# Graph layer with edge messages, attention mixing and expert feed-forward

A Trainium2 kernel in raw Bass, and a series of changes to it. Each change is traced through the code, then its result is given.

The kernel is one hand-synchronised block in which each engine runs its own instruction stream and counting semaphores order every hand-over. In the edge-filter phase, each of `STEPS` steps handles four columns of 128 edges. The tensor engine forms their second-layer products in PSUM banks 3 to 6, the scalar and vector engines move them into a ring of record slots `ST`, and the GPSIMD queue scatters the slots to DRAM. The records are later read back in `GROUPS` groups, turned into messages, summed per receiving block by one-hot matmuls and added into `acc` at offsets loaded from `goff`. Last, the expert weights are split into high and low parts in two alternating halves, and the tensor engine multiplies each expert by all `NB` node tiles.

## The inputs

The reference program's inputs, by name, type and shape:

~~~text
x: float32 [1250, 512]
src: int32 [40000]
dst: int32 [40000]
edge_attr_20: float32 [40000, 20]
edge_attr_3: float32 [40000, 3]
edge_weight: float32 [40000]
L0_gnn_W_in2f_s: float32 [128, 128]
L0_gnn_W_in2f_v: float32 [128, 128]
L0_gnn_Wf1: float32 [20, 128]
L0_gnn_bf1: float32 [128]
L0_gnn_Wf2: float32 [128, 768]
L0_gnn_bf2: float32 [768]
L0_gnn_W1_s: float32 [256, 128]
L0_gnn_W1_v: float32 [256, 128]
L0_gnn_W2_s: float32 [128, 128]
L0_gnn_W2_v: float32 [128, 128]
L0_mix_Wq: float32 [512, 512]
L0_mix_Wk: float32 [512, 512]
L0_mix_Wv: float32 [512, 512]
L0_mix_Wo: float32 [512, 512]
L0_mix_bo: float32 [512]
L0_ffn_Ins_tk: float32 [1, 16, 512]
L0_ffn_gate_w: float32 [512, 8]
L0_ffn_expert_w: float32 [8, 512, 512]
L0_ffn_expert_b: float32 [8, 512]
L0_ffn_gamma_w: float32 [8, 512]
L0_ffn_beta_w: float32 [8, 512, 512]
L0_ffn_rmod_w: float32 [512, 8]
~~~

## The kernel

This version passes the check below. Parts that the changes do not touch are left out, as marked.

~~~python
from contextlib import ExitStack
import numpy as np
import concourse.bass as bass
from concourse import mybir
F32 = mybir.dt.float32
F32R = mybir.dt.float32r
BF16 = mybir.dt.bfloat16
I32 = mybir.dt.int32
ALU = mybir.AluOpType
ACT = mybir.ActivationFunctionType
AX_X = mybir.AxisListType.X
ds = bass.ds
P = 128
GROUP = 512
TPQ = GROUP // P
QPI = 4
STEP = 4
RING = 4
EPS = 1e-5
def upto(i, per, j):
    return i * per + (j + 1)
def whole(i, s, n):
    return i * (QPI * n) + (s + 1) * n
def real(count):
    return not isinstance(count, int) or count >= 1
def gps_layer(nc, x, src, dst, edge_attr_20, edge_attr_3, edge_weight, W_in2f_s, W_in2f_v, Wf1, bf1, Wf2, bf2,
              W1_s, W1_v, W2_s, W2_v, Wq, Wk, Wv, Wo, bo, Ins_tk, gate_w, expert_w, expert_b, gamma_w, beta_w,
              rmod_w, out):
    N, D = x.shape
    E, R = edge_attr_20.shape
    C = W_in2f_s.shape[0]
    KD = D // P
    NB = 10
    NT = N // NB
    HEADS, DH = 8, 64
    X8, OUT = expert_w.shape[0], expert_w.shape[2]
    NI = Ins_tk.shape[1]
    GROUPS = (E + NB * (GROUP - 1)) // GROUP
    GROUPS = -(-GROUPS // QPI) * QPI
    NCOL = GROUPS * TPQ
    FULL = E // P
    REM = E - FULL * P
    RC1 = FULL + 1
    SPARE = NCOL - FULL
    REC = 4 * C + 8
    COLS = RING * STEP
    STEPS = -(-RC1 // STEP)
    LOOPED = STEPS * STEP
    MSG = 8 * C
    Y0 = float(1.0 / np.sqrt(4.0 * np.pi))
    assert NB * NT == N and NT <= P and C == P and RC1 <= LOOPED <= NCOL and REM % 32 == 0 and OUT == D
    rec_dram = nc.dram_tensor("edge_records", [NCOL * P, REC], F32, kind="Internal").ap()
    tab_dram = nc.dram_tensor("node_table", [N, 4 * C], F32, kind="Internal").ap()
    ctx = ExitStack()
    with ctx:
        def sb(name, shape, dt=F32):
            return ctx.enter_context(nc.sbuf_tensor(name, shape, dt))
        def sem(name):
            return ctx.enter_context(nc.semaphore(name))
        def sems(name, n):
            return [sem(f"{name}{k}") for k in range(n)]
        PS = ctx.enter_context(nc.psum_tensor("PS", [P, 8, 512], F32))
        X = sb("X", [P, NB, D])
# ... lines 64 to 99 left out
        WE_SLOTS = 3
# ... lines 101 to 103 left out
        RR = sb("RR", [P, r2_words + r1_words])
        R2, R1 = RR[:, 0:r2_words], RR[:, r2_words:r2_words + r1_words]
        at = [0]
        def r2(words):
            a = at[0]
            at[0] += words
            assert at[0] <= r2_words
            return R2[:, a:a + words]
# ... lines 112 to 133 left out
        def rounded(name, word, shape, base=r1_base):
            return nc.alloc_sbuf_tensor_at(name, shape, F32R, offset=base + 4 * word)
        fT = rounded("fT", fT_at, [P, 2, 512], r2_base)
        class Carve:
            def __init__(self, start=0):
                self.at = start
            def __call__(self, words):
                a = self.at
                self.at += words
                assert self.at <= r1_words, self.at
                return R1[:, a:a + words]
        c1 = Carve()
        wqkv = c1(3 * KD * D).rearrange("p (w k n) -> p w k n", w=3, k=KD)
        KN = c1(NB * D).rearrange("p (t n) -> p t n", t=NB)
        VN = c1(NB * D).rearrange("p (t n) -> p t n", t=NB)
        QT = c1(KD * NB * NT).rearrange("p (t k n) -> p t k n", t=NB, k=KD)
        wo = c1(KD * D).rearrange("p (k n) -> p k n", k=KD)
        c1_late = c1.at
        XN = c1(2 * D).rearrange("p (s n) -> p s n", s=2)
        XT = c1(2 * KD * NT).rearrange("p (s k n) -> p s k n", s=2, k=KD)
        TAB = c1(2 * D).rearrange("p (s n) -> p s n", s=2)
        QW = c1(D)
        wsv = c1(2 * C).rearrange("p (w n) -> p w n", w=2)
        MO = wqkv[:, 0, :, :]
# ... lines 158 to 160 left out
        ZW, ZPAD = 96, 104
# ... lines 162 to 176 left out
        ST = c2(COLS * REC).rearrange("p (s r) -> p s r", r=REC)
# ... lines 178 to 185 left out
        RBS, GBS, MBS, OHS, PSS = 6, 5, 2, 3, 4
        GROWS, MROWS = 5, 7
        c3 = [r2_words + acc_at]
        def below(words):
            c3[0] -= words
            assert c3[0] >= 0
            return RR[:, c3[0]:c3[0] + words]
        GB = below(GBS * TPQ * GROWS * C).rearrange("p (s t k n) -> p s t k n", s=GBS, t=TPQ, k=GROWS)
        RB = below(RBS * TPQ * REC).rearrange("p (s t r) -> p s t r", s=RBS, t=TPQ)
        OH = below(OHS * TPQ * P).rearrange("p (s t n) -> p s t n", s=OHS, t=TPQ)
        MB = below(MBS * TPQ * MROWS * C).rearrange("p (s t k n) -> p s t k n", s=MBS, t=TPQ, k=MROWS)
        c4 = Carve()
        AT = c4(2 * 8 * P).rearrange("p (s k n) -> p s k n", s=2, k=8)
        S1 = c4(2 * 4 * P).rearrange("p (s k n) -> p s k n", s=2, k=4)
        sz = c4(2 * P).rearrange("p (s n) -> p s n", s=2)
        XF = c4(2 * D).rearrange("p (s n) -> p s n", s=2)
# ... lines 202 to 293 left out
        comb_ready, combT_psum, combT_ready, bias_psum = (sem("combine_ready"), sem("combineT_psum"),
                                                          sem("combineT_ready"), sem("expert_bias_psum"))
        eo_psum, eo_used = sem("expert_psum"), sem("expert_used")
        bias_added = sem("expert_bias_added")
        o_out = sem("output_stored")
        block = ctx.enter_context(nc.Block())
        row_parts = (slice(0, NT // 16 * 16), slice(NT // 16 * 16, NT))
        quads = [(t, min(4, NB - t)) for t in range(0, NB, 4)]
        XF_SPREAD = NB - 3
        def xf_bank(t):
            return 7 if t < XF_SPREAD else (0, 1, 7)[t - XF_SPREAD]
        MO_STEP = 1
        MI_STEP = MO_STEP + KD
        GAM_STEP = MI_STEP + 1
        Y_STEP = GAM_STEP + 1
        BETA_STEP = Y_STEP + KD * NB
        BETA_PER = 2
        BB_STEP = BETA_STEP + X8 * KD // BETA_PER
        ZERO_STEP = BB_STEP + 1
        GOFF_STEP = GAM_STEP + 3
        ZERO_PARTS = 10
        assert ZERO_STEP + ZERO_PARTS <= STEPS
        ACT_COLS = 2
        DVE_COLS = STEP - ACT_COLS
        def landed(c):
            return 16 * STEP * len(range(c, STEPS, RING))
        def exists(i, c):
            return not isinstance(i, int) or RING * i + c < STEPS
        def columns_of(i, c):
            first = (i * RING + c) * STEP
            return slice(first, first + STEP) if isinstance(i, int) else ds(first, STEP)
        @block.sync
        def _(sp):
            xv = x.rearrange("(t p) d -> p t d", p=NT)
            for ts, s in zip((slice(0, 2), slice(2, NB)), x_in):
                for rows in row_parts:
                    sp.dma_start(X[rows, ts, :], xv[rows, ts, :]).then_inc(s, 16)
            sp.dma_start(wsv[:, 0, :], W_in2f_s).then_inc(wsv_in, 16)
            sp.dma_start(wsv[:, 1, :], W_in2f_v).then_inc(wsv_in, 16)
# ... lines 333 to 372 left out
            sp.wait_ge(onehot, NCOL)
            sp.wait_ge(d_ready, GROUPS)
            sp.wait_ge(pc_ready, NCOL)
            sp.wait_ge(b_ready, GROUPS)
            sp.wait_ge(summed, NCOL)
            for e in range(X8):
                if e >= WE_SLOTS:
                    sp.wait_ge(we_split_l, e - WE_SLOTS + 1)
                sp.dma_start(we[:, e % WE_SLOTS], expert_w[e].rearrange("(k p) n -> p k n", p=P))\
                    .then_inc(we_in[e % WE_SLOTS], 16)
# ... lines 383 to 390 left out
        def _(pool):
            steps = [0]
            def step(ins):
                steps[0] += 1
                ins.then_inc(pool_step, 1)
                pool.wait_ge(pool_step, steps[0])
            g = nc.gpsimd
            g.memset(srci[:, :], 0)
            g.memset(dsti[:, :], 0)
            g.memset(rraw[:, :, :], 1.0).then_inc(edge_zero, 1)
            pool.wait_ge(edge_zero, 1)
            g.dma_start(rraw[:, 0:FULL, :], edge_attr_3[0:P * FULL, :].rearrange("(p c) i -> p c i", p=P))\
                .then_inc(edge_in, 16)
# ... lines 404 to 414 left out
            g.iota(iota_f[:, :], pattern=[[1, P]], base=0, channel_multiplier=0,
                   allow_small_or_imprecise_dtypes=True).then_inc(consts, 1)
            g.memset(meta[:, :, :], 0.0)
            g.memset(rcut[:, :], 0.0)
# ... lines 419 to 423 left out
            g.iota(kd[:, :], pattern=[[P, SPARE]], base=-REM, channel_multiplier=1,
                   allow_small_or_imprecise_dtypes=True)
            g.iota(goff[:, :], pattern=[[1, GROUPS]], base=0, channel_multiplier=0).then_inc(consts, 1)
            pool.wait_ge(edge_zero, 2)
            g.dma_start(rcut[:, 0:FULL], edge_weight[0:P * FULL].rearrange("(p c) -> p c", p=P)).then_inc(rcut_in, 16)
            g.dma_start(rcut[0:REM, FULL:RC1], edge_weight.rearrange("(n o) -> n o", o=1)[P * FULL:E, :])\
# ... lines 430 to 435 left out
            g.dma_start(wf1[32:32 + R, :], Wf1).then_inc(wf_in, 16)
            pool.wait_ge(b2_parts, 1)
            for k in range(3):
                g.dma_start(b2s[k:k + 1, :, :].rearrange("p k n -> p (k n)"), b2p[k][k:k + 1, :])\
                    .then_inc(b2_placed, 16)
            pool.wait_ge(v_psum, 1)
            g.dma_start(Fe[:, 0:FULL, :], edge_attr_20[0:P * FULL, :].rearrange("(p c) r -> p c r", p=P))\
                .then_inc(f_in, 16)
            g.dma_start(Fe[0:REM, FULL, :], edge_attr_20[P * FULL:E, :]).then_inc(f_in, 16)
            pool.wait_ge(places_ready, 1)
            g.memset(empty, 0.0).then_inc(empty_ready, 1)
            pool.wait_ge(empty_ready, 1)
            for c in range(LOOPED, NCOL):
                g.indirect_dma_start(out=rec_dram, out_offset=bass.IndirectOffsetOnAxis(ap=posi[:, c:c + 1], axis=0),
                                     in_=empty, in_offset=None).then_inc(empty_scattered, 16)
            def scatter(i, c):
                for j in range(c * STEP, (c + 1) * STEP):
                    if j % STEP < ACT_COLS:
                        pool.wait_ge(w_act, (i * RING + c) * ACT_COLS + j % STEP + 1)
                    else:
                        pool.wait_ge(w_dve, (i * RING + c) * DVE_COLS + j % STEP - ACT_COLS + 1)
                    pool.wait_ge(staged, upto(i, RING, c))
                    pool.sem_inc(indirect_turn, 1)
                    place = bass.IndirectOffsetOnAxis(ap=idxst[:, j:j + 1], axis=0)
                    g.indirect_dma_start(out=rec_dram, out_offset=place,
                                         in_=ST[:, j, :], in_offset=None).then_inc(scattered[c], 16)
            for m in range(STEPS):
                scatter(m // RING, m % RING)
            for q in range(GROUPS):
                pool.wait_ge(rec_in[q % RBS], 16 * (q // RBS + 1))
                if q >= GBS:
                    pool.wait_ge(pc_ready, (q - GBS + 1) * TPQ)
                    pool.wait_ge(summed, (q - GBS + 1) * TPQ)
                pool.sem_inc(indirect_turn, 1)
                for t in range(TPQ):
                    idx = RB[:, q % RBS, t, 4 * C + 4:4 * C + 5].bitcast(I32)
# ... lines 472 to 474 left out
            for t in range(NB):
                r, w = rstd[0:NT, t:t + 1], newton[0:NT, t:t + 1]
                pool.wait_ge(std2_ready, t + 1)
                step(g.tensor_tensor(w, r, r, ALU.mult))
                step(g.tensor_tensor(w, w, var_eps[0:NT, t:t + 1], ALU.mult))
                step(g.tensor_scalar(w, w, -0.5, 1.5, ALU.mult, ALU.add))
                g.tensor_tensor(r, r, w, ALU.mult).then_inc(rstd2_ready, 1)
                if t % 2 == 0:
                    pool.wait_ge(rstd2_ready, t + 1)
                    if t >= 2:
                        pool.wait_ge(xfT_psum, t - 1)
                    g.tensor_scalar(XF[0:NT, 0, :], X[0:NT, t, :], aggr[0:NT, t, 0:1], r, ALU.subtract, ALU.mult)\
                        .then_inc(xf_even, 1)
        @block.scalar
        def _(act):
            a = nc.scalar
            def std_of(ts, part):
                act.wait_ge(var_ready, part + 1)
                a.activation(rstd[0:NT, ts], var_eps[0:NT, ts], ACT.Sqrt).then_inc(std_ready, 1)
            def evac_xT(t):
                act.wait_ge(xT_psum, t + 1)
                if t >= 2:
                    act.wait_ge(v_psum, t - 1)
                a.activation(XT[:, t % 2, :, :].rearrange("p k n -> p (k n)"), PS[:, t % 2, 0:KD * NT], ACT.Copy)\
                    .then_inc(xT_ready, 1)
# ... lines 500 to 505 left out
            for t in range(NB):
# ... lines 507 to 517 left out
                act.wait_ge(v_psum, t + 1)
                a.activation(VN[0:NT, t, :], PS[0:NT, 5, :], ACT.Copy).then_inc(v_ready, 1)
                act.wait_ge(qT_psum, t + 1)
                a.activation(QT[:, t, :, :].rearrange("p k n -> p (k n)"), PS[:, 6, 0:KD * NT], ACT.Copy)\
# ... lines 522 to 529 left out
            act.wait_ge(wf_in, 64)
            a.activation(wf1_high[:, :], wf1[:, :], ACT.Copy).then_inc(wf2_h, 1)
            a.activation(wf2_high[:, :, :], wf2[:, :, :], ACT.Copy).then_inc(wf2_h, 1)
            act.wait_ge(b2_psum, 1)
            a.activation(b2_rows, PS[:, 3, :], ACT.Copy).then_inc(b2_ready, 1)
            def radial(i, c):
                m = i * RING + c
                act.wait_ge(f_used, m + 1)
                if real(m - 1):
                    act.wait_ge(z_psum, m - 1)
                a.activation(fT[:, c % 2, :], PS[:, 0, :], ACT.Copy).then_inc(fT_ready, 1)
            def log_part(i, c):
                m = i * RING + c
                h = c % 2
                act.wait_ge(z_psum, m + 1)
                if real(m - 1):
                    act.wait_ge(h_ready, m - 1)
                a.activation(tz[:, h, :], PS[:, 1 + h, :], ACT.Abs).then_inc(log_stage, 1)
                act.wait_ge(log_stage, m * 3 + 1)
                a.activation(tz[:, h, :], tz[:, h, :], ACT.Exp, scale=-1.0).then_inc(log_stage, 1)
                act.wait_ge(log_stage, m * 3 + 2)
                a.activation(tz[:, h, :], tz[:, h, :], ACT.Ln, bias=half[:, 0:1], scale=0.5).then_inc(log_stage, 1)
            def high(i, c):
                m = i * RING + c
                act.wait_ge(h_ready, m + 1)
                if real((m - 1) * STEP):
                    act.wait_ge(w_psum, (m - 1) * STEP)
                a.activation(h_high[:, c % 2, :], hT[:, c % 2, :], ACT.Copy).then_inc(hh_ready, 1)
            def column(i, c, j):
                m = i * RING + c
                act.wait_ge(w_psum, m * STEP + j + 1)
                act.wait_ge(staged, m + 1)
                a.activation(ST[:, c * STEP + j, 0:4 * C], PS[:, 3 + j, :], ACT.Copy).then_inc(w_act, 1)
            def filters(i, c):
                if exists(i, c + 1):
                    high(i, c + 1)
                column(i, c, 0)
                if exists(i, c + 3):
                    log_part(i, c + 3)
                column(i, c, 1)
                if exists(i, c + 4):
                    radial(i, c + 4)
            radial(0, 0)
            radial(0, 1)
            log_part(0, 0)
            radial(0, 2)
            log_part(0, 1)
            radial(0, 3)
            log_part(0, 2)
            high(0, 0)
            for m in range(STEPS):
                filters(m // RING, m % RING)
            def direction_products(q):
                act.wait_ge(g_ready, q + 1)
                for t in range(TPQ):
                    if q >= MBS:
                        act.wait_ge(summed, (q - MBS) * TPQ + t + 1)
                    for k in range(3):
                        last = a.activation(MB[:, q % MBS, t, k:k + 5:4, :], GB[:, q % GBS, t, 0:k + 3:k + 2, :],
                                            ACT.Copy, scale=RB[:, q % RBS, t, 4 * C + k:4 * C + k + 1])
                    last.then_inc(pc_ready, 1)
            for q in range(GROUPS):
                direction_products(q)
            def evac_sums(t):
# ... lines 594 to 600 left out
            def ssp_part(t):
# ... lines 602 to 606 left out
                a.activation(S1[:, h, 1:4, 0:NT], PS[:, 4 * h + 2, NT:4 * NT].rearrange("p (k n) -> p k n", n=NT),
                             ACT.Copy).then_inc(v1_ready, 1)
                act.wait_ge(s_abs, 2 * t + 1)
                a.activation(sz[:, h, 0:NT], sz[:, h, 0:NT], ACT.Exp, scale=-1.0).then_inc(s_abs, 1)
                act.wait_ge(s_abs, 2 * t + 2)
                a.activation(sz[:, h, 0:NT], sz[:, h, 0:NT], ACT.Ln, bias=half[:, 0:1], scale=0.5).then_inc(s_ln, 1)
            def split_high(e):
                act.wait_ge(we_in[e % WE_SLOTS], 16 * (e // WE_SLOTS + 1))
                if e >= 2:
                    act.wait_ge(eo_psum, (e - 1) * NB)
                a.activation(we_high[:, e % 2, :, :], we[:, e % WE_SLOTS, :, :], ACT.Copy).then_inc(we_split_h, 1)
            def inverse_std(t):
                act.wait_ge(var2_ready, t + 1)
                a.activation(rstd[0:NT, t:t + 1], var_eps[0:NT, t:t + 1], ACT.Ln).then_inc(std2_step, 1)
                act.wait_ge(std2_step, t + 1)
                a.activation(rstd[0:NT, t:t + 1], rstd[0:NT, t:t + 1], ACT.Exp, scale=-0.5).then_inc(std2_ready, 1)
            def xT_high_part(t):
                act.wait_ge(xfT_psum, t + 1)
                a.activation(xT_high[:, :, t * NT:(t + 1) * NT],
                             PS[:, xf_bank(t), 0:KD * NT].rearrange("p (k n) -> p k n", k=KD),
                             ACT.Copy).then_inc(xT_h, 1)
            act.wait_ge(summed, NCOL)
            a.activation(gate_high[:, :, :], gate[:, :, :], ACT.Copy).then_inc(gate_h, 1)
            evac_sums(0)
            for t in range(NB + 4):
# ... lines 632 to 641 left out
            for q, (t0, n) in enumerate(quads):
                act.wait_ge(logitT_psum, q + 1)
                a.activation(comb_t[0:X8, t0:t0 + n, :], PS[0:X8, 3 + q, 0:n * NT].rearrange("p (t n) -> p t n", t=n),
                             ACT.Copy).then_inc(logitT_ready, 1)
            act.wait_ge(shift_ready, 1)
            a.activation(prob[0:NT], prob[0:NT], ACT.Exp).then_inc(prob_exp, 1)
            split_high(1)
            for q, (t0, n) in enumerate(quads):
                act.wait_ge(combT_psum, q + 1)
                a.activation(comb_t[0:X8, t0:t0 + n, :],
                             PS[0:X8, (0, 1, 3)[q], 0:n * NT].rearrange("p (t n) -> p t n", t=n),
                             ACT.Copy).then_inc(combT_ready, 1)
            for e in range(2, X8):
                split_high(e)
        @block.vector
        def _(dve):
            v = nc.vector
            steps = [0]
            def step(ins):
                steps[0] += 1
                ins.then_inc(dve_step, 1)
                dve.wait_ge(dve_step, steps[0])
            def statistics(ts, part):
                dve.wait_ge(x_in[part], 32)
                for t in ts:
                    last = v.bn_stats(stats[0:NT, t, :], X[0:NT, t, :])
# ... lines 668 to 673 left out
                step(v.tensor_copy(mean[0:NT, cols], aggr[0:NT, cols, 0]))
            def inverse_root(ts, part):
                cols = slice(ts[0], ts[-1] + 1)
                dve.wait_ge(std_ready, part + 1)
                step(v.reciprocal(rstd[0:NT, cols], rstd[0:NT, cols]))
            def normal(t):
                if t >= 2:
                    dve.wait_ge(xT_psum, t - 1)
                v.tensor_scalar(XN[0:NT, t % 2, :], X[0:NT, t, :], mean[0:NT, t:t + 1], rstd[0:NT, t:t + 1],
                                ALU.subtract, ALU.mult).then_inc(xn_ready, 1)
# ... lines 684 to 724 left out
            def count_block(t):
                step(v.tensor_scalar(tA, bkt, float(t), None, ALU.is_equal))
                step(v.tensor_tensor_scan(tB, ones[:, 0:RC1], tA, 0.0, ALU.mult, ALU.add))
                v.tensor_copy(cnt[:, t:t + 1], tB[:, RC1 - 1:RC1]).then_inc(counts_ready, 1)
                step(v.tensor_tensor(tA, tA, tB, ALU.mult))
                step(v.tensor_tensor(rnk, rnk, tA, ALU.add))
# ... lines 731 to 745 left out
            def add_base(b):
                step(v.tensor_scalar(tA, bkt, float(b), off[:, b:b + 1], ALU.is_equal, ALU.mult))
                step(v.tensor_tensor(rnk, rnk, tA, ALU.add))
# ... lines 749 to 756 left out
            def shift(bank, dst, mx, psum_ready, t, signal):
                dve.wait_ge(psum_ready, t + 1)
                src3 = PS[0:NT, bank, :].rearrange("p (h d) -> p h d", h=HEADS)
                step(v.reduce_max(mx[0:NT, :], src3, AX_X))
                v.tensor_tensor(dst.rearrange("p (h d) -> p h d", h=HEADS), src3,
                                mx[0:NT, :].unsqueeze(2).to_broadcast([NT, HEADS, DH]), ALU.subtract)\
                    .then_inc(signal, 1)
            def normalise(dst, sm, exp_ready, t, signal):
                dve.wait_ge(exp_ready, t + 1)
                d3 = dst.rearrange("p (h d) -> p h d", h=HEADS)
                step(v.reduce_sum(sm[0:NT, :], d3, AX_X))
                step(v.reciprocal(sm[0:NT, :], sm[0:NT, :]))
                v.tensor_tensor(d3, d3, sm[0:NT, :].unsqueeze(2).to_broadcast([NT, HEADS, DH]), ALU.mult)\
                    .then_inc(signal, 1)
# ... lines 771 to 808 left out
            def stage_f(i, c):
                m = i * RING + c
                if real(m - 1):
                    dve.wait_ge(f_used, m - 1)
                v.tensor_copy(Fst[:, c % 2, :, 0:R].bitcast(F32R), Fe[:, columns_of(i, c), :]).then_inc(f_high, 1)
            def stage_f_low(i, c):
                m = i * RING + c
                dve.wait_ge(f_high, m + 1)
                v.tensor_tensor(Fst[:, c % 2, :, 32:32 + R], Fe[:, columns_of(i, c), :], Fst[:, c % 2, :, 0:R],
                                ALU.subtract).then_inc(f_staged, 1)
            def stage(i, c):
                cols = columns_of(i, c)
                if real(i):
                    dve.wait_ge(scattered[c], i * (16 * STEP))
                v.tensor_copy(ST[:, c * STEP:(c + 1) * STEP, 4 * C:REC], meta[:, cols, :])
                v.tensor_copy(idxst[:, c * STEP:(c + 1) * STEP], posi[:, cols]).then_inc(staged, 1)
            def hidden(i, c):
                m = i * RING + c
                h = c % 2
                dve.wait_ge(log_stage, m * 3 + 3)
                if real(m - 1):
                    dve.wait_ge(hh_ready, m - 1)
                    dve.wait_ge(hl_ready, m - 1)
                v.scalar_tensor_tensor(hT[:, h, :], PS[:, 1 + h, :], 0.0, tz[:, h, :], ALU.max, ALU.add)\
                    .then_inc(h_ready, 1)
            def low(i, c):
                m = i * RING + c
                h = c % 2
                dve.wait_ge(hh_ready, m + 1)
                if real((m - 1) * STEP):
                    dve.wait_ge(w_psum, (m - 1) * STEP)
                v.tensor_tensor(h_low[:, h, :], hT[:, h, :], h_high[:, h, :].bitcast(F32), ALU.subtract)\
                    .then_inc(hl_ready, 1)
            def column(i, c, j):
                m = i * RING + c
                dve.wait_ge(w_psum, m * STEP + j + 1)
                v.tensor_tensor(ST[:, c * STEP + j, 0:4 * C], PS[:, 3 + j, :], b2_rows, ALU.add)\
                    .then_inc(w_dve, 1)
            def context_bias(k):
                dve.wait_ge(mo_psum, k + 1)
                if k == 0:
                    dve.wait_ge(bo_in, 16)
                v.scalar_tensor_tensor(MO[:, k, :], bo_b, 1.0 / HEADS, PS[:, 7, :], ALU.mult, ALU.add).then_inc(mo_ready, 1)
# ... lines 852 to 860 left out
            def router_rows():
                dve.wait_ge(gam_psum, 1)
                v.tensor_copy(gam8, PS[:, 7, 0:X8])
                v.tensor_copy(rgam, PS[:, 7, 8:8 + X8])
                v.tensor_copy(gcol[0:X8, :], PS[0:X8, 7, 16:17]).then_inc(gam_read, 1)
            def add_mix(t):
                dve.wait_ge(y_psum, t + 1)
                v.tensor_tensor(X[0:NT, t, :], X[0:NT, t, :], PS[0:NT, 7, :], ALU.add).then_inc(mix_added, 1)
            def expert_rows():
                dve.wait_ge(beta_used, X8)
                v.scalar_tensor_tensor(bb[0:X8, :], be_row, gcol[0:X8, :], PS[0:X8, 7, :], ALU.mult, ALU.add)\
                    .then_inc(router_ready, 1)
                dve.wait_ge(router_ready, 1)
            def group_offsets():
                step(v.tensor_copy(tA[:, 0:GROUPS], goff[:, :]))
                step(v.tensor_scalar(tB[:, 0:GROUPS], tA[:, 0:GROUPS], endg[:, 0:1], None, ALU.is_ge))
                for b in range(1, NB - 1):
                    step(v.scalar_tensor_tensor(tB[:, 0:GROUPS], tA[:, 0:GROUPS], endg[:, b:b + 1], tB[:, 0:GROUPS],
                                                ALU.is_ge, ALU.add))
                step(v.tensor_scalar(goff[:, :], tB[:, 0:GROUPS], float(MSG), None, ALU.mult))
            def zero_sums(n):
                words = NB * MSG // ZERO_PARTS
                v.memset(acc[:, n * words:(n + 1) * words], 0.0).then_inc(acc_zero, 1)
            def filters(m):
                i, c = divmod(m, RING)
                if MO_STEP < m <= MO_STEP + KD:
                    context_bias(m - MO_STEP - 1)
                elif m == MI_STEP + 1:
                    router_parts()
                elif m == GAM_STEP + 1:
                    router_rows()
                elif Y_STEP + KD <= m <= Y_STEP + KD * NB and (m - Y_STEP) % KD == 0:
                    add_mix((m - Y_STEP) // KD - 1)
                elif m == GOFF_STEP:
                    group_offsets()
                elif m == BB_STEP:
                    expert_rows()
                elif ZERO_STEP <= m < ZERO_STEP + ZERO_PARTS:
                    zero_sums(m - ZERO_STEP)
                stage(i, c)
                if exists(i, c + 2):
                    hidden(i, c + 2)
                if exists(i, c + 1):
                    low(i, c + 1)
                if exists(i, c + 5):
                    stage_f(i, c + 5)
                column(i, c, 2)
                if exists(i, c + 5):
                    stage_f_low(i, c + 5)
                column(i, c, 3)
            dve.wait_ge(f_in, 32)
            stage_f(0, 0)
            stage_f(0, 1)
            stage_f_low(0, 0)
            stage_f_low(0, 1)
            stage_f(0, 2)
            stage_f_low(0, 2)
            dve.wait_ge(wf2_h, 2)
            v.tensor_tensor(wf1_low[:, :], wf1[:, :], wf1_high[:, :].bitcast(F32), ALU.subtract).then_inc(wf2_l, 1)
            stage_f(0, 3)
            stage_f_low(0, 3)
            v.tensor_tensor(wf2_low[:, :, :], wf2[:, :, :], wf2_high[:, :, :].bitcast(F32), ALU.subtract)\
                .then_inc(wf2_l, 1)
            hidden(0, 0)
# ... lines 925 to 938 left out
            def onehot_of(q, t):
                if q >= OHS and t == 0:
                    dve.wait_ge(summed, (q - OHS + 1) * TPQ)
                rec = RB[:, q % RBS, t, 4 * C:REC]
                v.tensor_scalar(OH[:, q % OHS, t, 0:NT], iota_f[:, 0:NT], rec[:, 3:4], rec[:, 5:6], ALU.is_equal,
                                ALU.mult).then_inc(onehot, 1)
            def dot_first(q):
                p = MB[:, q % MBS]
                dve.wait_ge(pc_ready, (q + 1) * TPQ)
                v.tensor_tensor(p[:, :, 4, :], p[:, :, 4, :], p[:, :, 5, :], ALU.add).then_inc(dot_sum, 1)
            def dot_second(q):
                p = MB[:, q % MBS]
                dve.wait_ge(dot_sum, 2 * q + 1)
                v.tensor_tensor(p[:, :, 4, :], p[:, :, 4, :], p[:, :, 6, :], ALU.add).then_inc(dot_sum, 1)
            def message_d(q):
                vec = GB[:, q % GBS, :, 2:5, :]
                v.tensor_tensor(vec, vec, RB[:, q % RBS, :, 2 * C:3 * C].unsqueeze(2).to_broadcast([P, TPQ, 3, C]),
                                ALU.mult).then_inc(d_ready, 1)
            def message_b(q):
                m = MB[:, q % MBS]
                dve.wait_ge(dot_sum, 2 * q + 2)
                if q >= MBS:
                    dve.wait_ge(summed, (q - MBS + 1) * TPQ)
                v.tensor_tensor(m[:, :, 3, :], m[:, :, 4, :], RB[:, q % RBS, :, 3 * C:4 * C], ALU.mult).then_inc(b_ready, 1)
            def flush(q):
                word = dve.value_load(goff[0:1, q:q + 1], min_val=0, max_val=(NB - 1) * MSG)
                dve.wait_ge(summed, (q + 1) * TPQ)
                if q:
                    dve.wait_ge(flushed, q)
                dst_ap = acc[0:NT, ds(word, MSG)]
                b = 2 * (q % PSS)
                v.tensor_tensor(dst_ap, dst_ap, PS[0:NT, b:b + 2, :].rearrange("p b n -> p (b n)"), ALU.add)\
                    .then_inc(flushed, 1)
            for c in range(RING):
                dve.wait_ge(scattered[c], landed(c))
# ... lines 974 to 995 left out
            def activate(t):
                dve.wait_ge(s_ln, t + 1)
                dve.wait_ge(v1_ready, t + 1)
                v.scalar_tensor_tensor(S1[:, t % 2, 0, 0:NT], PS[:, 4 * (t % 2) + 2, 0:NT], 0.0, sz[:, t % 2, 0:NT],
                                       ALU.max, ALU.add).then_inc(s_ready, 1)
            def add_gnn(t):
                gnn = PS[0:NT, 3, :]
# ... lines 1003 to 1010 left out
            def normal2_odd(t):
                dve.wait_ge(rstd2_ready, t + 1)
                if t >= 2:
                    dve.wait_ge(xfT_psum, t - 1)
                v.tensor_scalar(XF[0:NT, 1, :], X[0:NT, t, :], aggr[0:NT, t, 0:1], rstd[0:NT, t:t + 1], ALU.subtract,
                                ALU.mult).then_inc(xf_odd, 1)
            def xT_low_part(t):
                dve.wait_ge(xT_h, t + 1)
                v.tensor_tensor(xT_low[:, :, t * NT:(t + 1) * NT],
                                PS[:, xf_bank(t), 0:KD * NT].rearrange("p (k n) -> p k n", k=KD),
                                xT_high[:, :, t * NT:(t + 1) * NT].bitcast(F32), ALU.subtract).then_inc(xT_l, 1)
            def split_low(e):
                dve.wait_ge(we_split_h, e + 1)
                if e >= 2:
                    dve.wait_ge(eo_psum, (e - 1) * NB)
                v.tensor_tensor(we_low[:, e % 2, :, :], we[:, e % WE_SLOTS, :, :], we_high[:, e % 2, :, :].bitcast(F32),
                                ALU.subtract).then_inc(we_split_l, 1)
            dve.wait_ge(gate_h, 1)
            v.tensor_tensor(gate_low[:, :, :], gate[:, :, :], gate_high[:, :, :].bitcast(F32), ALU.subtract)\
# ... lines 1030 to 1066 left out
            for e in range(X8):
                for t in range(NB):
                    n = e * NB + t
                    dve.wait_ge(eo_psum, n + 1)
                    if e == 2:
                        dve.wait_ge(bias_added, t + 1)
# ... lines 1073 to 1085 left out
        def _(pe):
# ... lines 1087 to 1098 left out
            for t in range(NB):
# ... lines 1100 to 1125 left out
                if t == 4:
                    pe.wait_ge(counts_ready, NB)
                    te.matmul(PS[:, 7, 0:NB], ltri[:, :], cnt, start=True, stop=True)
                    te.matmul(PS[:, 7, NB:2 * NB], ones[:, 0:P], cnt, start=True, stop=True).then_inc(counts_psum, 1)
            pe.wait_ge(counts_read, 1)
            pe.wait_ge(k_norm, NB)
# ... lines 1132 to 1137 left out
            def context_wo(k):
                if k == 0:
                    pe.wait_ge(wo_in, 16)
                    pe.wait_ge(ctx_ready, 2)
                else:
                    pe.wait_ge(mo_ready, k)
                te.matmul(PS[:, 7, :], ctxT[:, k, :], wo[:, k, :], start=True, stop=True).then_inc(mo_psum, 1)
            def router_inputs():
                pe.wait_ge(mo_ready, KD)
# ... lines 1147 to 1189 left out
            def layer1(i, c):
                m = i * RING + c
                pe.wait_ge(fT_ready, m + 1)
                if real(m - 1):
                    pe.wait_ge(h_ready, m - 1)
                te.matmul(PS[:, 1 + c % 2, :], wf1_high[:, :], fT[:, c % 2, :], start=True, stop=False)
                te.matmul(PS[:, 1 + c % 2, :], wf1_low[:, :], fT[:, c % 2, :], start=False, stop=True)\
                    .then_inc(z_psum, 1)
            pe.wait_ge(b2_placed, 48)
            b2_parts3 = b2s[:, :, :].rearrange("p k n -> p (k n)")
            te.matmul(PS[:, 3, :], ones3[:, :], b2_parts3, start=True, stop=True).then_inc(b2_psum, 1)
            transposes(0, 0)
            transposes(0, 1)
            pe.wait_ge(wf2_l, 1)
            layer1(0, 0)
            transposes(0, 2)
            layer1(0, 1)
            transposes(0, 3)
            layer1(0, 2)
            pe.wait_ge(b2_ready, 1)
            pe.wait_ge(wf2_l, 2)
            def layer2(i, c, j):
                m = i * RING + c
                if j == 0:
                    pe.wait_ge(hl_ready, m + 1)
                if real(m) and j < ACT_COLS:
                    pe.wait_ge(w_act, (m - 1) * ACT_COLS + j + 1)
                elif real(m):
                    pe.wait_ge(w_dve, (m - 1) * DVE_COLS + j - ACT_COLS + 1)
                edges = slice(j * P, (j + 1) * P)
                if j < ACT_COLS:
                    te.matmul(PS[:, 3 + j, :], ones3[:, :], b2_parts3, start=True, stop=False)
                for part, weights in ((h_high, wf2_high), (h_high, wf2_low), (h_low, wf2_high)):
                    last = te.matmul(PS[:, 3 + j, :], part[:, c % 2, edges],
                                     weights[:, :, :].rearrange("p k n -> p (k n)"),
                                     start=(j >= ACT_COLS and weights is wf2_high and part is h_high), stop=part is h_low)
                last.then_inc(w_psum, 1)
            def filters(m):
                i, c = divmod(m, RING)
                layer2(i, c, 0)
                if exists(i, c + 3):
                    layer1(i, c + 3)
                layer2(i, c, 1)
                if exists(i, c + 4):
                    transposes(i, c + 4)
                layer2(i, c, 2)
                layer2(i, c, 3)
                if MO_STEP <= m < MO_STEP + KD:
                    context_wo(m - MO_STEP)
                elif m == MI_STEP:
                    router_inputs()
                elif m == GAM_STEP:
                    router_gamma()
                elif Y_STEP <= m < BETA_STEP:
                    mix((m - Y_STEP) // KD, (m - Y_STEP) % KD)
                elif BETA_STEP <= m < BB_STEP:
                    for n in range(BETA_PER):
                        beta(((m - BETA_STEP) * BETA_PER + n) // KD, ((m - BETA_STEP) * BETA_PER + n) % KD)
            for m in range(STEPS):
                filters(m)
            pe.wait_ge(h_ready, STEPS)
            pe.wait_ge(fT_ready, STEPS)
            pe.wait_ge(w_act, STEPS * ACT_COLS)
            pe.wait_ge(w_dve, STEPS * DVE_COLS)
            def sums(q):
                b = 2 * (q % PSS)
                pe.wait_ge(onehot, (q + 1) * TPQ)
                pe.wait_ge(d_ready, q + 1)
                if q >= PSS:
                    pe.wait_ge(flushed, q - PSS + 1)
                for t in range(TPQ):
                    te.matmul(PS[0:NT, b, :], OH[:, q % OHS, t, 0:NT],
                              GB[:, q % GBS, t, 1:5, :].rearrange("p k n -> p (k n)"),
                              start=(t == 0), stop=(t == TPQ - 1))
                pe.wait_ge(b_ready, q + 1)
                for t in range(TPQ):
                    te.matmul(PS[0:NT, b + 1, :], OH[:, q % OHS, t, 0:NT],
                              MB[:, q % MBS, t, 0:4, :].rearrange("p k n -> p (k n)"),
                              start=(t == 0), stop=(t == TPQ - 1)).then_inc(summed, 1)
            for q in range(GROUPS):
                sums(q)
            def transpose_sums(t):
# ... lines 1272 to 1299 left out
            def transpose_xf(t):
# ... lines 1301 to 1307 left out
                last.then_inc(xfT_psum, 1)
            pe.wait_ge(flushed, GROUPS)
            transpose_sums(0)
            transpose_sums(1)
# ... lines 1312 to 1321 left out
            def split_product(psum, xs, ws):
                (xh, xl), (wh, wl) = xs, ws
                terms = [(m, w, k) for k in range(KD) for m, w in ((xh, wh), (xh, wl), (xl, wh))]
                for n, (m, w, k) in enumerate(terms):
                    last = te.matmul(psum, m[:, k, :], w[:, k, :], start=(n == 0), stop=(n == len(terms) - 1))
                return last
            pe.wait_ge(gate_l, 1)
            for q in range(len(quads)):
                t0, n = quads[q]
                pe.wait_ge(xT_l, t0 + n)
                terms = [(m, w, k) for k in range(KD)
                         for m, w in ((xT_high, gate_high), (xT_low, gate_high), (xT_high, gate_low))]
                for j, (m, w, k) in enumerate(terms):
                    last = te.matmul(PS[0:X8, 3 + q, 0:n * NT], w[:, k, :], m[:, k, t0 * NT:(t0 + n) * NT],
                                     start=(j == 0), stop=(j == len(terms) - 1))
                last.then_inc(logitT_psum, 1)
            for q, (t0, n) in enumerate(quads):
                pe.wait_ge(logitT_ready, q + 1)
                for t in range(t0, t0 + n):
                    last = te.transpose(PS[0:NT, 2, t * X8:(t + 1) * X8], comb_t[0:X8, t, :], ident[0:X8, 0:X8])
            last.then_inc(logit_psum, 1)
            for e in range(X8):
                pe.wait_ge(we_split_l, e + 1)
                for t in range(NB):
                    n = e * NB + t
                    if n == 4:
                        pe.wait_ge(comb_ready, 1)
                        for u in range(NB):
                            last = te.transpose(PS[0:X8, (0, 1, 3)[u // 4], (u % 4) * NT:(u % 4 + 1) * NT],
                                                comb[0:NT, u, :], idn)
                            if u % 4 == 3 or u == NB - 1:
                                last.then_inc(combT_psum, 1)
                    if n >= 4:
                        pe.wait_ge(eo_used, n - 3)
                    split_product(PS[0:NT, 4 + n % 4, :], [x[:, :, t * NT:(t + 1) * NT] for x in (xT_high, xT_low)],
                                  (we_high[:, e % 2], we_low[:, e % 2])).then_inc(eo_psum, 1)
                    if e == 1:
                        if t == 0:
                            pe.wait_ge(combT_ready, 3)
                        elif t >= 2:
                            pe.wait_ge(bias_added, t - 1)
                        te.matmul(PS[0:NT, t % 2, :], comb_t[0:X8, t, :], bb[0:X8, :], start=True, stop=True)\
                            .then_inc(bias_psum, 1)
_INS = ["x", "src", "dst", "edge_attr_20", "edge_attr_3", "edge_weight", "L0_gnn_W_in2f_s", "L0_gnn_W_in2f_v",
        "L0_gnn_Wf1", "L0_gnn_bf1", "L0_gnn_Wf2", "L0_gnn_bf2", "L0_gnn_W1_s", "L0_gnn_W1_v", "L0_gnn_W2_s",
        "L0_gnn_W2_v", "L0_mix_Wq", "L0_mix_Wk", "L0_mix_Wv", "L0_mix_Wo", "L0_mix_bo", "L0_ffn_Ins_tk",
        "L0_ffn_gate_w", "L0_ffn_expert_w", "L0_ffn_expert_b", "L0_ffn_gamma_w", "L0_ffn_beta_w", "L0_ffn_rmod_w"]
def kernel(**inputs):
    import concourse.bacc as bacc
    from concourse.bass_utils import run_bass_kernel_spmd
    nc = bacc.Bacc("TRN2", target_bir_lowering=False, num_devices=1)
    arrays, args = {}, []
    for name in _INS:
        a = np.ascontiguousarray(inputs[name])
        arrays[f"in_{name}"] = a
        args.append(nc.dram_tensor(f"in_{name}", a.shape, mybir.dt.from_np(a.dtype), kind="ExternalInput").ap())
    shape = tuple(np.shape(inputs["x"]))
    args.append(nc.dram_tensor("out_0", shape, F32, kind="ExternalOutput").ap())
# ... lines 1380 to 1382 left out
~~~

## The check

Each version is built for the chip and then run in the instruction-level simulator with its race detector on. The run must end, and the outputs must be finite and agree with the reference within bounds. A version can fail by a data race (a PSUM bank conflict among them), a semaphore race, a deadlock, NaN or inf, wrong values, a read of memory that it has not written, or a refusal by the build. The simulator fills memory that was never written with NaN and refuses most reads of bytes that still belong to an earlier tile.

## Change 1, to the kernel above

~~~diff
--- before.py
+++ after.py
@@ -450,10 +450,10 @@
                                      in_=empty, in_offset=None).then_inc(empty_scattered, 16)
             def scatter(i, c):
                 for j in range(c * STEP, (c + 1) * STEP):
-                    if j % STEP < ACT_COLS:
-                        pool.wait_ge(w_act, (i * RING + c) * ACT_COLS + j % STEP + 1)
+                    if j % STEP == 0:
+                        pool.wait_ge(w_act, upto(i, RING, c))
                     else:
-                        pool.wait_ge(w_dve, (i * RING + c) * DVE_COLS + j % STEP - ACT_COLS + 1)
+                        pool.wait_ge(w_dve, upto(i, RING * (STEP - 1), c * (STEP - 1) + j % STEP - 1))
                     pool.wait_ge(staged, upto(i, RING, c))
                     pool.sem_inc(indirect_turn, 1)
                     place = bass.IndirectOffsetOnAxis(ap=idxst[:, j:j + 1], axis=0)
@@ -555,18 +555,17 @@
                 if real((m - 1) * STEP):
                     act.wait_ge(w_psum, (m - 1) * STEP)
                 a.activation(h_high[:, c % 2, :], hT[:, c % 2, :], ACT.Copy).then_inc(hh_ready, 1)
-            def column(i, c, j):
+            def first_column(i, c):
                 m = i * RING + c
-                act.wait_ge(w_psum, m * STEP + j + 1)
+                act.wait_ge(w_psum, m * STEP + 1)
                 act.wait_ge(staged, m + 1)
-                a.activation(ST[:, c * STEP + j, 0:4 * C], PS[:, 3 + j, :], ACT.Copy).then_inc(w_act, 1)
+                a.activation(ST[:, c * STEP, 0:4 * C], PS[:, 3, :], ACT.Copy).then_inc(w_act, 1)
             def filters(i, c):
                 if exists(i, c + 1):
                     high(i, c + 1)
-                column(i, c, 0)
+                first_column(i, c)
                 if exists(i, c + 3):
                     log_part(i, c + 3)
-                column(i, c, 1)
                 if exists(i, c + 4):
                     radial(i, c + 4)
             radial(0, 0)
@@ -902,6 +901,7 @@
                     hidden(i, c + 2)
                 if exists(i, c + 1):
                     low(i, c + 1)
+                column(i, c, 1)
                 if exists(i, c + 5):
                     stage_f(i, c + 5)
                 column(i, c, 2)
@@ -1212,13 +1212,13 @@
                 m = i * RING + c
                 if j == 0:
                     pe.wait_ge(hl_ready, m + 1)
-                if real(m) and j < ACT_COLS:
-                    pe.wait_ge(w_act, (m - 1) * ACT_COLS + j + 1)
+                if real(m) and j == 0:
+                    pe.wait_ge(w_act, m)
                 elif real(m):
-                    pe.wait_ge(w_dve, (m - 1) * DVE_COLS + j - ACT_COLS + 1)
+                    pe.wait_ge(w_dve, (m - 1) * (STEP - 1) + j)
                 edges = slice(j * P, (j + 1) * P)
-                if j < ACT_COLS:
-                    te.matmul(PS[:, 3 + j, :], ones3[:, :], b2_parts3, start=True, stop=False)
+                if j == 0:
+                    te.matmul(PS[:, 3, :], ones3[:, :], b2_parts3, start=True, stop=False)
                 for part, weights in ((h_high, wf2_high), (h_high, wf2_low), (h_low, wf2_high)):
                     last = te.matmul(PS[:, 3 + j, :], part[:, c % 2, edges],
                                      weights[:, :, :].rearrange("p k n -> p (k n)"),
@@ -1249,8 +1249,8 @@
                 filters(m)
             pe.wait_ge(h_ready, STEPS)
             pe.wait_ge(fT_ready, STEPS)
-            pe.wait_ge(w_act, STEPS * ACT_COLS)
-            pe.wait_ge(w_dve, STEPS * DVE_COLS)
+            pe.wait_ge(w_act, STEPS)
+            pe.wait_ge(w_dve, STEPS * (STEP - 1))
             def sums(q):
                 b = 2 * (q % PSS)
                 pe.wait_ge(onehot, (q + 1) * TPQ)
~~~

The change moves column 1 of each step from the scalar engine to the vector engine's `column`, re-counts the waits on `w_act` and `w_dve`, and issues the bias matmul for column 0 only. Two things are to be checked: whether every wait on `w_act` and `w_dve` names its own column's increment, and whether the first matmul of each column in `layer2` carries `start=True`.

The scalar engine's `first_column` raises `w_act` once a step, and the vector engine's `column` raises `w_dve` for columns 1, 2 and 3 in that order. With m = i * RING + c, `scatter` waits for `w_act` m + 1 and `w_dve` 3m + j % STEP, so column 1 of step 1 is count 4. `layer2` asks for m and 3(m - 1) + j, the same columns one step back. The counts hold.

The flag is `start=(j >= ACT_COLS and weights is wf2_high and part is h_high)`, and `ACT_COLS = 2` stands. For j = 1 it is False on all three products, and the bias matmul that opened bank 4 is now under `if j == 0`. The group in `PS[:, 4, :]` has no opening matmul.

The Trainium skill's PSUM page says such a matmul adds where the written bit is set, and that `nrt_init` leaves every bit set. Where a bit is set, column 1 of step 0 therefore takes in PSUM contents that `layer2` never wrote. From step 1 it would add onto the previous step's sum.

Verdict: it reads memory that it has not written, or goes out of bounds.

Result: the version read memory that it had not written, or went out of bounds.

~~~text
RuntimeError: Attempt to read data for psum tensor PS (id: 1) accessed memory that's partially uninitialized
~~~

## Change 2, to the kernel above

~~~diff
--- before.py
+++ after.py
@@ -450,10 +450,10 @@
                                      in_=empty, in_offset=None).then_inc(empty_scattered, 16)
             def scatter(i, c):
                 for j in range(c * STEP, (c + 1) * STEP):
-                    if j % STEP < ACT_COLS:
-                        pool.wait_ge(w_act, (i * RING + c) * ACT_COLS + j % STEP + 1)
+                    if j % STEP == 0:
+                        pool.wait_ge(w_act, upto(i, RING, c))
                     else:
-                        pool.wait_ge(w_dve, (i * RING + c) * DVE_COLS + j % STEP - ACT_COLS + 1)
+                        pool.wait_ge(w_dve, upto(i, RING * (STEP - 1), c * (STEP - 1) + j % STEP - 1))
                     pool.wait_ge(staged, upto(i, RING, c))
                     pool.sem_inc(indirect_turn, 1)
                     place = bass.IndirectOffsetOnAxis(ap=idxst[:, j:j + 1], axis=0)
@@ -555,18 +555,17 @@
                 if real((m - 1) * STEP):
                     act.wait_ge(w_psum, (m - 1) * STEP)
                 a.activation(h_high[:, c % 2, :], hT[:, c % 2, :], ACT.Copy).then_inc(hh_ready, 1)
-            def column(i, c, j):
+            def first_column(i, c):
                 m = i * RING + c
-                act.wait_ge(w_psum, m * STEP + j + 1)
+                act.wait_ge(w_psum, m * STEP + 1)
                 act.wait_ge(staged, m + 1)
-                a.activation(ST[:, c * STEP + j, 0:4 * C], PS[:, 3 + j, :], ACT.Copy).then_inc(w_act, 1)
+                a.activation(ST[:, c * STEP, 0:4 * C], PS[:, 3, :], ACT.Copy).then_inc(w_act, 1)
             def filters(i, c):
                 if exists(i, c + 1):
                     high(i, c + 1)
-                column(i, c, 0)
+                first_column(i, c)
                 if exists(i, c + 3):
                     log_part(i, c + 3)
-                column(i, c, 1)
                 if exists(i, c + 4):
                     radial(i, c + 4)
             radial(0, 0)
@@ -902,6 +901,7 @@
                     hidden(i, c + 2)
                 if exists(i, c + 1):
                     low(i, c + 1)
+                column(i, c, 1)
                 if exists(i, c + 5):
                     stage_f(i, c + 5)
                 column(i, c, 2)
@@ -1212,17 +1212,17 @@
                 m = i * RING + c
                 if j == 0:
                     pe.wait_ge(hl_ready, m + 1)
-                if real(m) and j < ACT_COLS:
-                    pe.wait_ge(w_act, (m - 1) * ACT_COLS + j + 1)
+                if real(m) and j == 0:
+                    pe.wait_ge(w_act, m)
                 elif real(m):
-                    pe.wait_ge(w_dve, (m - 1) * DVE_COLS + j - ACT_COLS + 1)
+                    pe.wait_ge(w_dve, (m - 1) * (STEP - 1) + j)
                 edges = slice(j * P, (j + 1) * P)
-                if j < ACT_COLS:
-                    te.matmul(PS[:, 3 + j, :], ones3[:, :], b2_parts3, start=True, stop=False)
+                if j == 0:
+                    te.matmul(PS[:, 3, :], ones3[:, :], b2_parts3, start=True, stop=False)
                 for part, weights in ((h_high, wf2_high), (h_high, wf2_low), (h_low, wf2_high)):
                     last = te.matmul(PS[:, 3 + j, :], part[:, c % 2, edges],
                                      weights[:, :, :].rearrange("p k n -> p (k n)"),
-                                     start=(j >= ACT_COLS and weights is wf2_high and part is h_high), stop=part is h_low)
+                                     start=(j > 0 and weights is wf2_high and part is h_high), stop=part is h_low)
                 last.then_inc(w_psum, 1)
             def filters(m):
                 i, c = divmod(m, RING)
@@ -1249,8 +1249,8 @@
                 filters(m)
             pe.wait_ge(h_ready, STEPS)
             pe.wait_ge(fT_ready, STEPS)
-            pe.wait_ge(w_act, STEPS * ACT_COLS)
-            pe.wait_ge(w_dve, STEPS * DVE_COLS)
+            pe.wait_ge(w_act, STEPS)
+            pe.wait_ge(w_dve, STEPS * (STEP - 1))
             def sums(q):
                 b = 2 * (q % PSS)
                 pe.wait_ge(onehot, (q + 1) * TPQ)
~~~

The change gives column 1 of each step to the vector engine's `column`, re-counts `w_act` and `w_dve`, and ties `layer2`'s bias matmul and `start` flag to column 0. Two things are to be checked: whether each of the four columns opens its accumulation exactly once and receives the bias exactly once, and whether `scatter` and `layer2` wait for the `w_dve` count of their own column.

Column 0 lands in bank 3. Its bias matmul with `start=True` opens the group, `j > 0` is false for its three products, and `first_column` copies the sum without adding `b2_rows`. Columns 1, 2 and 3 land in banks 4, 5 and 6 with no bias matmul. Only the pair `h_high`, `wf2_high` satisfies the flag, and it comes first in the tuple, so each bank is opened once. The vector engine's `column` then adds `b2_rows` once, for j = 1, 2 and 3.

Those calls raise `w_dve` three times a step in that order, so column j of step m is count 3m + j. `scatter` computes `upto(i, RING * (STEP - 1), c * (STEP - 1) + j % STEP - 1)`, which is 12i + 3c + j % STEP, the same number. Before reusing bank 3 + j, `layer2` waits for 3(m - 1) + j, the previous step's evacuation of that bank. `w_act` rises once a step, and `scatter` asks for m + 1 and `layer2` for m. The closing waits equal the totals, `STEPS` and `STEPS * (STEP - 1)`.

Verdict: it passes the check.

Result: the version passed the check.

## Change 3, to the kernel above

~~~diff
--- before.py
+++ after.py
@@ -450,10 +450,10 @@
                                      in_=empty, in_offset=None).then_inc(empty_scattered, 16)
             def scatter(i, c):
                 for j in range(c * STEP, (c + 1) * STEP):
-                    if j % STEP < ACT_COLS:
-                        pool.wait_ge(w_act, (i * RING + c) * ACT_COLS + j % STEP + 1)
+                    if j % STEP == 0:
+                        pool.wait_ge(w_act, upto(i, RING, c))
                     else:
-                        pool.wait_ge(w_dve, (i * RING + c) * DVE_COLS + j % STEP - ACT_COLS + 1)
+                        pool.wait_ge(w_dve, upto(i, RING * (STEP - 1), c * (STEP - 1) + j % STEP - 1))
                     pool.wait_ge(staged, upto(i, RING, c))
                     pool.sem_inc(indirect_turn, 1)
                     place = bass.IndirectOffsetOnAxis(ap=idxst[:, j:j + 1], axis=0)
@@ -555,18 +555,17 @@
                 if real((m - 1) * STEP):
                     act.wait_ge(w_psum, (m - 1) * STEP)
                 a.activation(h_high[:, c % 2, :], hT[:, c % 2, :], ACT.Copy).then_inc(hh_ready, 1)
-            def column(i, c, j):
+            def first_column(i, c):
                 m = i * RING + c
-                act.wait_ge(w_psum, m * STEP + j + 1)
+                act.wait_ge(w_psum, m * STEP + 1)
                 act.wait_ge(staged, m + 1)
-                a.activation(ST[:, c * STEP + j, 0:4 * C], PS[:, 3 + j, :], ACT.Copy).then_inc(w_act, 1)
+                a.activation(ST[:, c * STEP, 0:4 * C], PS[:, 3, :], ACT.Copy).then_inc(w_act, 1)
             def filters(i, c):
                 if exists(i, c + 1):
                     high(i, c + 1)
-                column(i, c, 0)
+                first_column(i, c)
                 if exists(i, c + 3):
                     log_part(i, c + 3)
-                column(i, c, 1)
                 if exists(i, c + 4):
                     radial(i, c + 4)
             radial(0, 0)
@@ -902,6 +901,7 @@
                     hidden(i, c + 2)
                 if exists(i, c + 1):
                     low(i, c + 1)
+                column(i, c, 1)
                 if exists(i, c + 5):
                     stage_f(i, c + 5)
                 column(i, c, 2)
~~~

The change moves column 1 of each step from the scalar engine to the vector engine's `column` and re-counts the waits in `scatter`, leaving the tensor engine's code as it was. Two things are to be checked: whether column 1 receives the bias exactly once between `layer2` and `column`, and whether the tensor engine's waits on `w_act` and `w_dve` match the increments now made per step.

`layer2` still runs the bias matmul into bank 4 under `if j < ACT_COLS`, with `ACT_COLS = 2`, and the vector engine's `column(i, c, 1)` adds `b2_rows` again. Column 1 gets the bias twice, a fault that shows only when outputs are compared.

`first_column` raises `w_act` once a step, while `layer2` waits for `(m - 1) * ACT_COLS + j + 1`. At m = 1 that is 1 and 2: step 0 gives 1, and `layer2(0, 1, 0)` raises `w_psum` to 5, which lets step 1's `first_column` give 2. `w_dve` rises by three a step against a demand of two, so those waits ask for too little, but no engine is stopped for good by them.

At m = 2, j = 0 the tensor engine needs `w_act` 3. That is `first_column(0, 2)`, which waits for `w_psum` 2 * STEP + 1 = 9. Steps 0 and 1 raised `w_psum` to 8, and the ninth increment is the `last.then_inc(w_psum, 1)` of the waiting `layer2(0, 2, 0)` itself. Neither engine can move, and the vector engine's `column(0, 2, 1)`, which needs 10, stops with them.

Verdict: it deadlocks.

Result: the version deadlocked.

~~~text
DeadlockException: Deadlock detected!
simulate(): machine quiescent with 21 timeline(s) still parked — deadlock:
  core 0 I-121: parked on SemWait { wait: SyncWait { sync_type: semaphore, id: 156, ant_name: Some("mix_added"), wait_mode: sem_ge_imm, wait_value: Some(10), wait_reg: None }, receive_overhead_ns: 0 }
  core 0 I-13473: parked on DeviceAcquire { device: Engine { engine: PE, component: WAIT_STAGE }, role: OTHER, parts: DeviceParts { mask: 65535, mode: 0 } }
  core 0 I-13473: parked on SemWait { wait: SyncWait { sync_type: semaphore, id: 181, ant_name: Some("filter_by_act"), wait_mode: sem_ge_imm, wait_value: Some(3), wait_reg: None }, receive_overhead_ns: 29 }
  core 0 I-13474: parked on DeviceAcquire { device: Engine { engine: PE, component: WAIT_STAGE }, role: OTHER, parts: DeviceParts { mask: 65535, mode: 0 } }
[cut]
~~~
